# A change to a kernel

A Trainium2 kernel in raw Bass. Each change is traced through the code before it is run; then its result is given, and at the end why.

## The inputs

The reference program's inputs, by name, type and shape:

~~~text
x: float32 [16, 128, 256]
ctx_2048: float32 [16, 128, 256]
L0_attn_norm1_w: float32 [256]
L0_attn_left_W: float32 [256, 256]
L0_attn_left_b: float32 [256]
L0_attn_right_W: float32 [256, 256]
L0_attn_right_b: float32 [256]
L0_attn_conv_w: float32 [4, 256]
L0_attn_conv_b: float32 [256]
L0_attn_ga_W: float32 [256, 256]
L0_attn_ga_b: float32 [256]
L0_attn_gx_W: float32 [256, 256]
L0_attn_gx_b: float32 [256]
L0_attn_a_param: float32 [256]
L0_attn_out_W: float32 [256, 256]
L0_attn_out_b: float32 [256]
L0_attn_norm2_w: float32 [256]
L0_attn_up1_W: float32 [256, 768]
L0_attn_up1_b: float32 [768]
L0_attn_up2_W: float32 [256, 768]
L0_attn_up2_b: float32 [768]
L0_attn_down_W: float32 [768, 256]
L0_attn_down_b: float32 [256]
L0_xattn_ssm_kernel: float32 [16, 256]
L0_xattn_D: float32 [16]
L0_ffn_gate_w: float32 [64, 256]
L0_ffn_w_gate: float32 [64, 256, 176]
L0_ffn_w_up: float32 [64, 256, 176]
L0_ffn_w_down: float32 [64, 176, 256]
L0_ffn_sh_gate: float32 [352, 256]
L0_ffn_sh_up: float32 [352, 256]
L0_ffn_sh_down: float32 [256, 352]
~~~

## The kernel

This version passes the check below. Parts that the changes do not touch are left out, as marked.

~~~python
from contextlib import ExitStack
import concourse.bass as bass
from concourse import mybir
F32 = mybir.dt.float32
I32 = mybir.dt.int32
ALU = mybir.AluOpType
ACT = mybir.ActivationFunctionType
AX = mybir.AxisListType
P = 128
B, S, D = 16, 128, 256
T = B * S
C = D // P
G = 4
NB = B // G
TG = NB * S
F = 768
FJ = F // P
HD = 8
HEADS = S // HD
CH = 2 * HEADS
CH_DVE = 22
PAIRS = HD * (HD + 1) // 2
PW = PAIRS * NB
E, FE, CAP, TOPK = 64, 176, 64, 6
FH = FE // 2
FS = 352
FSC = [128, 128, 96]
EP = E // 2
RING = 8
DRING = 6
WRING = 12
ROW = D + E
YR = 4
NY = (T + P) * YR
NBLK = T // P
KW = P - 1 + D
DVE_SUMS = (3, 7, 11, 15)
PE_SUMS = tuple(b for b in range(NBLK) if b not in DVE_SUMS)
EPS_RMS, EPS_LN, LRU_C = 1e-8, 1e-5, 8.0
COLS = {}
for _name, _n in (("norm1", C), ("norm2", C), ("left_b", C), ("right_b", C), ("conv_b", C), ("conv_w", 4 * C),
                  ("ga_b", C), ("gx_b", C), ("a_param", C), ("up1_b", FJ), ("up2_b", FJ)):
    COLS[_name] = sum(n for _, n in COLS.values()), _n
NCOLS = sum(n for _, n in COLS.values())
DOFF = [sum(HD - k for k in range(d)) for d in range(HD)]
class Steps:
    def __init__(self, sem, per):
        self.sem, self.per = sem, per
    def begin(self, g):
        self.base, self.n = self.per * g, 0
    def did(self, ins):
        ins.then_inc(self.sem, 1)
        self.n += 1
        return self.base + self.n
    def end(self):
        assert self.n == self.per, (self.n, self.per)
class Shared:
    pass
def build(nc, x, ctx_in, cols_in, outb_in, downb_in, d_in, kpad_in, wlr_in, wg_in, wo_in, wup_in, wdn_in,
# ... lines 60 to 62 left out
        x, ctx_in, cols_in, outb_in, downb_in, d_in, kpad_in, wlr_in, wg_in
    v.wo_in, v.wup_in, v.wdn_in, v.wgate_in, v.wsh_in, v.wshd_in, v.wgu_in, v.wd_in, v.out = \
        wo_in, wup_in, wdn_in, wgate_in, wsh_in, wshd_in, wgu_in, wd_in, out
    v.rows_dram = nc.dram_tensor("rows_dram", (T + P, ROW), F32, kind="Internal").ap()
    v.taps_dram = nc.dram_tensor("taps_dram", (HEADS, KW), F32, kind="Internal").ap()
    v.y_dram = nc.dram_tensor("y_dram", (NY, D), F32, kind="Internal").ap()
    with ExitStack() as stack:
        def sb(name, shape, dt=F32):
            return stack.enter_context(nc.sbuf_tensor(name, shape, dt))
        def sem(name):
            return stack.enter_context(nc.semaphore(name))
        v.cols = sb("cols", [P, NCOLS])
        v.outb, v.downb = sb("outb", [P, D]), sb("downb", [P, D])
        v.d_sb = sb("d_sb", [HEADS, 1])
        v.ident = sb("ident", [P, P])
        v.ones = sb("ones", [P, NB * E])
        v.zeros = sb("zeros", [P, (YR - 1) * D])
        v.table = sb("table", [P, 1])
        v.eps_rms, v.eps_ln, v.one = sb("eps_rms", [P, 1]), sb("eps_ln", [P, 1]), sb("one", [P, 1])
        v.lru = sb("lru", [P, 3, C])
        v.tnum = sb("tnum", [P, NB])
        v.trash = sb("trash", [P, 1])
        v.yoff = sb("yoff", [P, EP])
        v.wsh = sb("wsh", [P, C, 2 * FS])
        v.wshd = sb("wshd", [P, len(FSC), D])
        v.wgate = sb("wgate", [P, C, E])
        v.x3T = sb("x3T", [P, C, TG])
        v.votes = sb("votes", [P, NB, E])
        v.cand = sb("cand", [E, CAP + TG])
        v.sgl = sb("sgl", [P, 2, TG])
        v.taps = v.sgl[0:HEADS, 0, 0:KW]
        v.shh = sb("shh", [P, len(FSC), TG])
        v.first = sb("first", [E, CAP])
        v.firstd = sb("firstd", [E, 2, CAP])
        v.idx_all = sb("idx_all", [P, EP], I32)
        v.y_all = sb("y_all", [P, EP], I32)
        v.prob = sb("prob", [P, EP])
        wextra = sb("wextra", [P, 2 * C * 2 * FE + 4 * D])
        wregion = sb("wregion", [P, 11264])
        at = [0]
        def take(n, region=None):
            v = (region or wregion)[:, at[0]:at[0] + n]
            at[0] += n
            return v
# ... lines 107 to 112 left out
        def expert_weights(n, region):
            wgu = [take(2 * C * 2 * FE, region).rearrange("p (e c n) -> p e c n", e=2, c=C) for _ in range(n)]
            wd = [take(2 * 2 * D, region).rearrange("p (e f n) -> p e f n", e=2, f=2) for _ in range(n)]
            return list(zip(wgu, wd))
        at[0] = 0
        w_ring = expert_weights(4, wregion)
        v.he = take(2 * FE).rearrange("p (k n) -> p k n", k=2)
        v.sge = take(2 * FE).rearrange("p (k n) -> p k n", k=2)
        v.heT = take(2 * 2 * P).rearrange("p (k f n) -> p k f n", k=2, f=2)
        at[0] = 0
        yin_w = take(NBLK // 2 * YR * D).rearrange("p (k n) -> p k n", k=NBLK // 2)
        hregion = sb("hregion", [P, 13400])
        at[0] = 0
        v.xin = take(NB * D, hregion).rearrange("p (b n) -> p b n", b=NB)
        v.xn = take(NB * D, hregion).rearrange("p (b n) -> p b n", b=NB)
        v.xT = take(C * TG, hregion).rearrange("p (c n) -> p c n", c=C)
        v.left = take(C * TG, hregion).rearrange("p (c n) -> p c n", c=C)
# ... lines 130 to 138 left out
        v.gl = take(2 * TG, hregion).rearrange("p (k n) -> p k n", k=2)
        at[0] = 0
        h_ring = expert_weights(4, hregion)
        v.xg = take(RING * ROW, hregion).rearrange("p (r n) -> p r n", r=RING)
        v.xgT = take(2 * C * P, hregion).rearrange("p (k c n) -> p k c n", k=2, c=C)
        at[0] = 0
        yin_h = take(NBLK // 2 * YR * D, hregion).rearrange("p (k n) -> p k n", k=NBLK // 2)
        v.yin = [yin_w[:, k, :] for k in range(NBLK // 2)] + [yin_h[:, k, :] for k in range(NBLK // 2)]
        v.ctxT = sb("ctxT", [P, C, S * NB])
        cregion = sb("cregion", [P, 11008])
        at[0] = 0
        v.kv = take(2 * C * 4 * PW, cregion).rearrange("p (k c h n) -> p k c h n", k=2, c=C, h=4)
        v.ycv = take(C * HEADS * PW, cregion).rearrange("p (c h n) -> p c h n", c=C, h=HEADS)
        v.hankel = v.ycv.rearrange("p c h n -> p (c h n)")[:, 0:HEADS * 2 * P].rearrange("p (h n) -> p h n", h=HEADS)
# ... lines 153 to 155 left out
        at[0] = 0
        v.ring = h_ring + w_ring + expert_weights(WRING - 9, cregion)
        v.dout = take(DRING * D, cregion).rearrange("p (r n) -> p r n", r=DRING)
        at[0] = 0
        v.fin = take(NBLK * D, cregion).rearrange("p (k n) -> p k n", k=NBLK)
        v.ysum = take(NBLK * D, cregion).rearrange("p (k n) -> p k n", k=NBLK)
        at[0] = 0
        v.ring = expert_weights(1, wextra) + v.ring
        v.x2 = sb("x2", [P, NB, D])
        v.u = sb("u", [P, NB, D])
        v.rows = sb("rows", [P, NB, ROW])
        v.logit = sb("logit", [P, NB, E])
        v.pp = sb("pp", [P, NB, E + 2])
        v.pr = sb("pr", [P, NB, E + 2])
        v.mask = sb("mask", [P, NB, E])
        v.m8 = sb("m8", [P, NB, 8])
        v.flip = v.mask[:, 0:2, :]
        st = sb("st", [P, 12, NB])
        v.bn = sb("bn", [P, 2, NB, 6])
# ... lines 175 to 180 left out
        v.tb = [stack.enter_context(nc.psum_tensor(f"tb{k}", [P, 512], F32)) for k in range(2)]
        v.mb = [stack.enter_context(nc.psum_tensor(f"mb{k}", [P, 512], F32)) for k in range(4)]
        v.kb = [stack.enter_context(nc.psum_tensor(f"kb{k}", [P, 512], F32)) for k in range(2)]
        names = """consts_in x_in ctx_in_s idn flip_s turned toep_s tables lru_s tnum_s shw_in zero_out
            w_lr w_gates w_out w_up w_down taps_in taps_s taps_out kv_ready conv_done conv_evac
            ss1_s rms1_s inv1_s xn_s x_tr xT_s lr_done left_s right_s cvs gates_done gate_s act_a th_s dve_h
            mult_s lr_s out_done xo_s xs_s x1_s ss2_s rms2_s x1n_s x1_tr x1T_s up_done gelu_s h_s down_done y_s
            lnA_s sdA_s x2_s x2_tr q_s qstep qpool o_tr u_s lnB_s sdB_s x3_s x3_tr x3T_s logit_done logit_read exp_s
            dve_r rows_s rows_out vote_tr voteT_s pick_s pickT_s idx_s shu_done shg_s shh_s shd_done sh_s sums_out
            prob_s yi_s trash_s g_tr gT_s gu_done sg_s he_s ht_done heT_s dn_done dout_s sum_pe sum_dve stats_s aggr_s fsd f_s out_s isA_s isB_s isF_s shF_s mx_s consts_s""".split()
        for n, count in (("wring", WRING), ("gat", RING), ("scat", DRING), ("y", NBLK)):
            names += [f"{n}{k}" for k in range(count)]
        v.s = {n: sem(n) for n in names}
        with nc.Block() as block:
            sync_program(nc, block, v)
            pool_program(nc, block, v)
# ... lines 197 to 199 left out
def col(v, name, k, p=P):
    o, n = COLS[name]
    assert k < n
    return v.cols[0:p, o + k:o + k + 1]
def conv_bank(v, h, head):
    if head and h >= 12:
        return (v.tb[0], v.tb[1], v.kb[1], v.mb[0])[h - 12]
    return v.mb[h % 4]
def wait(e, sem, value):
    if not (isinstance(value, int) and value <= 0):
        e.wait_ge(sem, value)
def wait_apart(e, v, sem, value):
    if not isinstance(value, int):
        value = e.to_reg(value)
        e.wait_ge(v.s["consts_s"], 1)
    e.wait_ge(sem, value)
def over_groups(e, step):
    step(0, None, None)
    step(1, 0, None)
    for g in range(2, G):
        step(g, g - 1, g - 2)
    step(None, G - 1, G - 2)
def sync_program(nc, block, v):
    s = v.s
    @block.sync
    def _(e):
        def load_x(g):
            if not (isinstance(g, int) and g == 0):
                wait_apart(e, v, s["xn_s"], 4 * g)
                wait(e, s["xo_s"], g)
                wait(e, s["xs_s"], 2 * g)
            e.dma_start(v.xin, v.x[bass.ds(g * NB, NB), :, :].rearrange("b s d -> s b d")).then_inc(s["x_in"], 16)
        def load_ctx(g):
            if not (isinstance(g, int) and g == 0):
                wait_apart(e, v, s["kv_ready"], 4 * g)
            e.dma_start(v.ctxT[:], v.ctx_in[bass.ds(g, 1)].rearrange("o p c n -> (o p) c n")).then_inc(s["ctx_in_s"], 16)
# ... lines 236 to 239 left out
        e.dma_start(v.wlr, v.wlr_in).then_inc(s["w_lr"], 16)
        e.dma_start(v.outb[:], v.outb_in.to_broadcast((P, D))).then_inc(s["consts_in"], 16)
        e.dma_start(v.downb[:], v.downb_in.to_broadcast((P, D))).then_inc(s["consts_in"], 16)
        e.dma_start(v.wg, v.wg_in).then_inc(s["w_gates"], 16)
        e.dma_start(v.wo, v.wo_in).then_inc(s["w_out"], 16)
# ... lines 245 to 250 left out
        k = v.taps_dram[0:HEADS, 0:1]
        e.dma_start(v.hankel, bass.AP(k.tensor, k.offset, [[1, P], [KW, HEADS], [1, 2 * P]])).then_inc(s["tables"], 16)
        for dst, src in ((v.wgate[:], v.wgate_in), (v.wsh[:], v.wsh_in), (v.wshd[:], v.wshd_in)):
            e.dma_start(dst, src).then_inc(s["shw_in"], 16)
        load_x(1)
        e.wait_ge(s["idn"], 1)
        yv = v.y_dram.rearrange("(b p k) d -> p b (k d)", p=P, k=YR)
        rest = (YR - 1) * D
        for k in range(4):
            e.dma_start(yv[:, 4 * k:4 * k + 4, D:], v.zeros[:, None, :].to_broadcast((P, 4, rest))).then_inc(s["zero_out"], 16)
        e.dma_start(yv[:, NBLK, 0:rest], v.zeros[:]).then_inc(s["zero_out"], 16)
        e.dma_start(yv[:, NBLK, rest:], v.zeros[:, 0:D]).then_inc(s["zero_out"], 16)
        load_ctx(1)
        for g in range(2, G):
            load_x(g)
            load_ctx(g)
        def load_pair(p, place, name):
            e.dma_start(place[0], v.wgu_in[p:p + 1].rearrange("o p e c n -> (o p) e c n")).then_inc(s[name], 16)
            e.dma_start(place[1][0:FH], v.wd_in[p:p + 1].rearrange("o p e f n -> (o p) e f n")).then_inc(s[name], 16)
        load_pair(0, v.ring[0], "wring0")
        e.wait_ge(s["x2_s"], 4 * G)
# ... lines 272 to 276 left out
        e.wait_ge(s["o_tr"], 2 * G)
        for p in range(9, WRING):
            load_pair(p, v.ring[p], f"wring{p}")
        for p in range(WRING, EP):
            e.wait_ge(s["dn_done"], p - WRING + 1)
            load_pair(p, v.ring[p % WRING], f"wring{p % WRING}")
        for r in range(DRING):
            e.wait_ge(s[f"scat{r}"], 16 * len(range(r, EP, DRING)))
        e.wait_ge(s["sums_out"], 16 * G)
        for b in range(NBLK):
            e.dma_start(v.yin[b], v.y_dram[b * P * YR:(b + 1) * P * YR, :].rearrange("(s k) d -> s (k d)", k=YR)).then_inc(s[f"y{b}"], 16)
        for b in range(NBLK):
            e.wait_ge(s["f_s"], b + 1)
            e.dma_start(v.out[b], v.fin[:, b, :]).then_inc(s["out_s"], 16)
        e.wait_ge(s["out_s"], 16 * NBLK)
HDVE = 12
RDVE = 9
QSTEPS = 2 * HD - 1
QPART = 3
PDVE = 17
LAG = 4
def pool_program(nc, block, v):
    s = v.s
    psteps = Steps(s["qpool"], QSTEPS)
    @block.gpsimd
    def _(e):
        e.memset(v.zeros[:], 0.0).then_inc(s["idn"], 1)
        e.memset(v.ident[:], 0.0).then_inc(s["idn"], 1)
        e.wait_ge(s["idn"], 2)
        e.affine_select(out=v.ident[:], in_=v.ident[:], compare_op=ALU.not_equal, fill=1.0, base=0,
                        pattern=[[-1, P]], channel_multiplier=1).then_inc(s["idn"], 1)
        e.memset(v.flip, 0.0).then_inc(s["flip_s"], 1)
        e.wait_ge(s["flip_s"], 1)
        e.affine_select(out=v.flip, in_=v.flip, compare_op=ALU.not_equal, fill=1.0, base=1 - P,
                        pattern=[[E, 2], [1, E]], channel_multiplier=1).then_inc(s["flip_s"], 1)
        e.iota(v.tnum[:], pattern=[[-S, NB]], base=4096, channel_multiplier=-1, allow_small_or_imprecise_dtypes=True)
        e.iota(v.trash[:], pattern=[[1, 1]], base=T, channel_multiplier=1,
               allow_small_or_imprecise_dtypes=True).then_inc(s["tnum_s"], 1)
        e.dma_start(v.rows_dram[T:T + P, :], v.zeros[:, 0:ROW]).then_inc(s["rows_out"], 16)
        e.wait_ge(s["consts_in"], 16 * 3)
        def products(gt, hb):
            wait(e, s["ctx_in_s"], 16 * gt + 16)
            wait(e, s["conv_done"], HEADS * gt + 4 * (hb - 1))
            cx = v.ctxT[:].rearrange("p c (h n) -> p c h n", h=HEADS)[:, :, 4 * hb:4 * hb + 4, :]
            for d in range(HD):
                n = (HD - d) * NB
                last = e.tensor_tensor(v.kv[:, hb % 2, :, :, DOFF[d] * NB:DOFF[d] * NB + n],
                                       cx[:, :, :, 0:n], cx[:, :, :, d * NB:d * NB + n], ALU.mult)
            last.then_inc(s["kv_ready"], 1)
        def step(gh, gt, gs):
            if gt is not None:
                if gh is not None:
                    wait(e, s["cvs"], 8 * gh + 8)
                products(gt, 2)
                products(gt, 3)
            if gs is not None:
                rows_out(gs)
            if gh is not None:
                wait(e, s["x_in"], 16 * gh + 16)
                if gt is not None:
                    wait(e, s["x1n_s"], 4 * gh)
                e.tensor_tensor(v.xo, v.xin, v.outb[:, None, :].to_broadcast((P, NB, D)), ALU.add)\
                    .then_inc(s["xo_s"], 1)
                if gt is not None:
                    wait(e, s["x2_s"], 4 * gh)
                e.tensor_tensor(v.xs, v.xin, v.downb[:, None, :].to_broadcast((P, NB, D)), ALU.add)\
                    .then_inc(s["xs_s"], 1)
                products(gh, 0)
                products(gh, 1)
                wait(e, s["x1_s"], 2 * gh + 2)
                wait(e, s["x1n_s"], 4 * gh + 4)
                wait(e, s["xs_s"], 2 * gh + 1)
                e.tensor_tensor(v.xs, v.xs, v.xo, ALU.add).then_inc(s["xs_s"], 1)
            if gt is not None:
                psteps.begin(gt)
                wait(e, s["conv_evac"], HEADS * gt + HEADS)
                wait(e, s["q_s"], 2 * gt + 2)
                for f in query_products(e, v, psteps, slice(CH_DVE, CH)):
                    f()
                psteps.end()
            if gs is not None:
                store_sums(gs)
        def rows_out(g):
            wait(e, s["rows_s"], g + 1)
            e.dma_start(v.rows_dram[bass.ds(g * TG, TG), :].rearrange("(b s) n -> s b n", s=S), v.rows[:])\
                .then_inc(s["rows_out"], 16)
        def store_sums(g):
            wait(e, s["sh_s"], 2 * g + 2)
            e.dma_start(v.y_dram.rearrange("(b s k) d -> s b k d", s=S, k=YR)[:, bass.ds(g * NB, NB), 0, :], v.u[:])\
                .then_inc(s["sums_out"], 16)
        over_groups(e, step)
        def gather(p):
            r = p % RING
            if p >= RING:
                e.wait_ge(s["g_tr"], p - RING + 1)
                e.wait_ge(s["prob_s"], p - RING + 1)
            e.indirect_dma_start(out=v.xg[:, r, :], out_offset=None, in_=v.rows_dram[:, :],
                                 in_offset=bass.IndirectOffsetOnAxis(ap=v.idx_all[:, p:p + 1], axis=0))\
                .then_inc(s[f"gat{r}"], 16)
        def scatter(p):
            r = p % DRING
            e.wait_ge(s["dout_s"], p + 1)
            if p >= 2:
                e.wait_ge(s[f"scat{(p - 2) % DRING}"], 16 * ((p - 2) // DRING) + 16)
            e.indirect_dma_start(out=v.y_dram[:, :], out_offset=bass.IndirectOffsetOnAxis(ap=v.y_all[:, p:p + 1], axis=0),
                                 in_=v.dout[:, r, :], in_offset=None, compute_op=ALU.add, oob_is_err=True)\
                .then_inc(s[f"scat{r}"], 16)
        rows_out(G - 1)
        e.wait_ge(s["rows_out"], 16 * (G + 1))
        e.wait_ge(s["idx_s"], 2)
        for p in range(RING):
            gather(p)
        store_sums(G - 1)
        e.wait_ge(s["yi_s"], 1)
        e.wait_ge(s["zero_out"], 16 * 6)
        e.wait_ge(s["sums_out"], 16 * G)
        for i in range(EP + LAG):
            if i + RING < EP:
                gather(i + RING)
            if i >= LAG:
                scatter(i - LAG)
def act_program(nc, block, v):
    s = v.s
    mb, kb = v.mb, v.kb
    @block.scalar
    def _(e):
        def softplus():
            o, n = COLS["a_param"]
            ap = v.cols[:, o:o + n]
            e.wait_ge(s["consts_in"], 16 * 3)
            e.activation(v.lru[:, 0], ap, ACT.Abs).then_inc(s["lru_s"], 1)
            e.wait_ge(s["lru_s"], 1)
            e.activation(v.lru[:, 0], v.lru[:, 0], ACT.Exp, scale=-1.0).then_inc(s["lru_s"], 1)
            e.wait_ge(s["lru_s"], 2)
            e.wait_ge(s["consts_s"], 1)
            e.activation(v.lru[:, 0], v.lru[:, 0], ACT.Ln, bias=v.one[:]).then_inc(s["lru_s"], 1)
            e.activation(v.lru[:, 2], ap, ACT.Relu).then_inc(s["lru_s"], 1)
        def silu_shared(g, f):
            n, bank = FSC[f], (mb[0], mb[2], kb[0])[f]
            wait(e, s["shu_done"], (g * len(FSC) + f) * 2 + 1)
            if f >= 2:
                wait(e, s["shh_s"], g * len(FSC) + f - 1)
            e.activation(v.sgl[0:n, f % 2, :], bank[0:n, :], ACT.Silu).then_inc(s["shg_s"], 1)
        def taps_turned(n0, banks):
            for n, bank in enumerate(banks):
                e.wait_ge(s["turned"], n0 + n + 1)
                e.activation(v.toep[:, 2 * (n0 + n):2 * (n0 + n) + 2, :], bank[:].rearrange("p (h n) -> p h n", h=2), ACT.Copy)\
                    .then_inc(s["toep_s"], 1)
        def step(gh, gt, gs):
            head, tail = gh is not None, gt is not None
            def conv_out(h):
                wait(e, s["conv_done"], HEADS * gt + h + 1)
                e.activation(v.ycv[:, :, h, :], conv_bank(v, h, head)[:, 0:C * PW].rearrange("p (c n) -> p c n", c=C), ACT.Copy)\
                    .then_inc(s["conv_evac"], 1)
            def mean_square(src, dst, name):
                for b in range(NB):
                    last = e.activation(v.xn[:, b, :], src[:, b, :], ACT.Square, accum_out=dst[:, b:b + 1])
                last.then_inc(s[name], 1)
# ... lines 435 to 521 left out
        def hidden_columns(p):
            e.wait_ge(s["ht_done"], p + 1)
            if p >= 2:
                e.wait_ge(s["dn_done"], p - 1)
            e.activation(v.heT[0:FH, p % 2], mb[2 + p % 2][0:FH, 0:2 * P].rearrange("p (f n) -> p f n", f=2), ACT.Copy)\
                .then_inc(s["heT_s"], 1)
        def row_columns(p):
            e.wait_ge(s["g_tr"], p + 1)
            if p >= 2:
                e.wait_ge(s["gu_done"], p - 1)
            e.activation(v.xgT[:, p % 2], v.tb[p % 2][:, 0:C * P].rearrange("p (c n) -> p c n", c=C), ACT.Copy)\
                .then_inc(s["gT_s"], 1)
        def gate(p):
            e.wait_ge(s["gu_done"], p + 1)
            if p >= 2:
                e.wait_ge(s["he_s"], p - 1)
            e.activation(v.sge[:, p % 2, :], mb[p % 2][:, 0:FE], ACT.Silu).then_inc(s["sg_s"], 1)
# ... lines 539 to 545 left out
        def deviation(b):
            e.wait_ge(s["aggr_s"], b + 1)
            e.activation(v.sdF[:, b:b + 1], v.mvF[:, b, 1:2], ACT.Sqrt, bias=v.eps_ln[:]).then_inc(s["fsd"], 1)
        def normalise(b):
            e.wait_ge(s["shF_s"], b + 1)
            e.activation(v.fin[:, b, :], block_sum(v, b), ACT.Identity, bias=v.shF[:, b:b + 1], scale=v.isF[:, b:b + 1])\
                .then_inc(s["f_s"], 1)
        for b in range(NBLK + 1):
            if b < NBLK:
                deviation(b)
            if b >= 1:
                normalise(b - 1)
def block_sum(v, b):
    if b in DVE_SUMS:
        return v.ysum[:, b, :]
    return (v.tb + v.mb + v.kb)[PE_SUMS.index(b) % 8][:, 0:D]
def pe_program(nc, block, v):
    s = v.s
    tb, mb, kb = v.tb, v.mb, v.kb
    @block.tensor
    def _(e):
        def transposes(src, k, done, banks=tb):
            for b in range(2):
                for c in range(C):
                    last = e.transpose(banks[k][:, (b * C + c) * P:(b * C + c + 1) * P], src[:, 2 * k + b, c * P:(c + 1) * P],
                                       v.ident[:])
            last.then_inc(s[done], 1)
        def dense(bank, w, n0, rhs, done):
            for c in range(C):
                last = e.matmul(bank, w[:, c, n0:n0 + P], rhs[:, c, :], start=(c == 0), stop=(c == C - 1))
            last.then_inc(s[done], 1)
        def keep_clock(bank, n):
            for _ in range(n):
                e.matmul(bank[:], v.ident[:], v.zeros[:, 0:512], start=True, stop=True)
        e.wait_ge(s["idn"], 3)
        keep_clock(mb[0], 8)
        NF = len(FSC)
# ... lines 583 to 598 left out
        def votes_by_expert(g):
            for b in range(NB):
                last = e.transpose(kb[0][0:E, b * S:(b + 1) * S], v.votes[:, b, :], v.ident[:])
            last.then_inc(s["vote_tr"], 1)
        def turn_taps(n0, banks):
            for n, bank in enumerate(banks):
                e.matmul(bank[:], v.flip, v.hankel[:, 2 * (n0 + n):2 * (n0 + n) + 2, :], start=True, stop=True).then_inc(s["turned"], 1)
# ... lines 606 to 616 left out
            def features(g):
                wait(e, s["xn_s"], 4 * g + 4)
                for k in range(2):
                    transposes(v.xn, k, "x_tr", mb)
# ... lines 621 to 822 left out
        def down(p):
            wd = v.ring[p % WRING][1]
            e.wait_ge(s["heT_s"], p + 1)
            if p >= 2:
                e.wait_ge(s["dout_s"], p - 1)
            for f in range(2):
                for x in range(2):
                    last = e.matmul(kb[p % 2][x * CAP:(x + 1) * CAP, 0:D], v.heT[0:FH, p % 2, f, x * CAP:(x + 1) * CAP],
                                    wd[0:FH, x, f, :], start=(f == 0), stop=(f == 1))
            last.then_inc(s["dn_done"], 1)
        for i in range(EP + 3):
            if i < EP:
# ... lines 835 to 839 left out
            if 2 <= i <= EP + 1:
                hidden_turned(i - 2)
        e.wait_ge(s["dout_s"], EP)
        for n, b in enumerate(PE_SUMS):
            if n >= 8:
                e.wait_ge(s["f_s"], PE_SUMS[n - 8] + 1)
            e.wait_ge(s[f"y{b}"], 16)
            for k in range(YR):
                last = e.matmul(block_sum(v, b), v.ident[:], v.yin[b][:, k * D:(k + 1) * D], start=(k == 0), stop=(k == YR - 1))
            last.then_inc(s["sum_pe"], 1)
def query_products(e, v, steps, part):
    n_part = part.stop - part.start
    WIDE = HD * NB
    y = v.ycv.rearrange("p c h n -> p (c h) n")[:, part]
    q = v.q.rearrange("p c h n -> p (c h) n")[:, part]
    acc = v.acc.rearrange("p c h n -> p (c h) n")[:, part]
    tmp = v.tmp[:, :, part]
    def pair_of(ap, at, step, n):
        return bass.AP(ap.tensor, ap.offset + at, [list(ap.ap[0]), [step, 2], list(ap.ap[-2]), [1, n]])
    def both(d, low):
        n = (HD - d) * NB
        lo = tmp[:, low]
        hop = (CH * WIDE) * (1 - 2 * low)
        yd = y[:, :, DOFF[d] * NB:DOFF[d] * NB + n]
        wait(e, steps.sem, steps.base + steps.n)
        steps.did(e.tensor_tensor(pair_of(lo, d * NB, hop - d * NB, n), pair_of(q, 0, d * NB, n), pair_of(yd, 0, 0, n), ALU.mult))
    def diagonal():
        steps.did(e.tensor_tensor(acc, q, y[:, :, 0:WIDE], ALU.mult))
    def middle():
        d = HD // 2
        n = d * NB
        yd = y[:, :, DOFF[d] * NB:DOFF[d] * NB + n]
        wait(e, steps.sem, steps.base + steps.n)
        steps.did(e.tensor_tensor(pair_of(tmp[:, 0], n, -n, n), pair_of(q, 0, n, n), pair_of(yd, 0, 0, n), ALU.mult))
    def add(t, behind):
        wait(e, steps.sem, steps.base + steps.n - behind)
        steps.did(e.tensor_tensor(acc, acc, tmp[:, t], ALU.add))
    parts = [diagonal]
    for d in range(1, HD // 2):
        parts += [lambda d=d: both(d, 1), lambda d=d: both(HD - d, 0), lambda: add(0, 0), lambda: add(1, 0)]
    parts += [middle, lambda: add(0, 0)]
    assert len(parts) == QSTEPS
    return parts
def dve_program(nc, block, v):
    s = v.s
    tb, mb, kb = v.tb, v.mb, v.kb
    hsteps, rsteps, qsteps = Steps(s["dve_h"], HDVE), Steps(s["dve_r"], RDVE), Steps(s["qstep"], QSTEPS)
    psteps = Steps(s["pick_s"], PDVE)
    NF = len(FSC)
    @block.vector
    def _(e):
        e.memset(v.eps_rms[:], EPS_RMS)
        e.memset(v.eps_ln[:], EPS_LN)
        e.memset(v.one[:], 1.0)
        e.memset(v.ones[:], 1.0)
        e.memset(v.pp[:], 2.0)
        e.memset(v.rtv[:, :, :, 0:3], 0.0)
        e.memset(v.cand[:], 0.0)
        for x in range(2):
            for k in range(2):
                last = e.memset(v.yoff[x * CAP:(x + 1) * CAP, k::2], float(2 * k + x))
        last.then_inc(s["consts_s"], 1)
        e.wait_ge(s["consts_s"], 1)
        e.wait_ge(s["tnum_s"], 1)
        e.wait_ge(s["taps_in"], 32)
        e.tensor_tensor(v.taps[:, P - 1:P], v.taps[:, P - 1:P], v.d_sb[:], ALU.add).then_inc(s["taps_s"], 1)
        def norm_apply(dst, src, inv, done):
            for b in range(NB):
                e.tensor_scalar(dst[:, b, :], src[:, b, :], inv[:, b:b + 1], None, ALU.mult).then_inc(s[done], 1)
        def feature_copy(k, name, done, banks=tb):
            for c in range(C):
                e.tensor_scalar(v.xT[:, c, k * 2 * S:(k + 1) * 2 * S].rearrange("p (b s) -> p b s", b=2),
                                banks[k][:].rearrange("p (b c s) -> p b c s", b=2, c=C)[:, :, c, :],
                                col(v, name, c), None, ALU.mult).then_inc(s[done], 1)
        def votes_in(g):
            psteps.begin(g)
            wait(e, s["vote_tr"], g + 1)
            e.tensor_copy(v.cand[:, CAP:], kb[0][0:E, :]).then_inc(s["voteT_s"], 1)
            wait_apart(e, v, s["voteT_s"], g + 1)
        def rounds(a, b):
# ... lines 920 to 926 left out
        def keep_first():
            wait(e, psteps.sem, psteps.base + psteps.n)
            psteps.did(e.tensor_copy(v.cand[:, 0:CAP], v.first[:]))
            psteps.end()
        def shared_rows(g, f):
            n, bank = FSC[f], (mb[1], mb[3], kb[1])[f]
            wait(e, s["shg_s"], NF * g + f + 1)
            wait(e, s["shu_done"], (NF * g + f) * 2 + 2)
            e.tensor_tensor(v.shh[0:n, f, :], bank[0:n, :], v.sgl[0:n, f % 2, :], ALU.mult).then_inc(s["shh_s"], 1)
        def shared_sums(g):
            for k in range(2):
                wait(e, s["shd_done"], 2 * g + k + 1)
                e.tensor_tensor(v.u[:, 2 * k:2 * k + 2, :], kb[k][:].rearrange("p (b n) -> p b n", b=2),
                                v.rows[:, 2 * k:2 * k + 2, 0:D], ALU.add).then_inc(s["sh_s"], 1)
        def top_six(g):
            r, sem_r = rsteps, rsteps.sem
            wait(e, s["exp_s"], g + 1)
            n = r.did(e.tensor_reduce(v.sm, v.logit[:], AX.X, ALU.add))
            wait(e, sem_r, n)
            n = r.did(e.reciprocal(v.sm, v.sm))
            wait(e, sem_r, n)
            pv = v.pp[:, :, 2:]
            n = r.did(e.tensor_tensor(pv, v.logit[:], v.sm[:, :, None].to_broadcast((P, NB, E)), ALU.mult))
            wait_apart(e, v, sem_r, n)
            for b in range(NB):
                last = e.max(v.m8[:, b, :], v.pp[:, b, :])
            n = r.did(last)
            e.tensor_copy(v.rows[:, :, D:], pv).then_inc(s["rows_s"], 1)
            wait_apart(e, v, sem_r, n)
            for b in range(NB):
                last = e.match_replace(v.pr[:, b, :], v.m8[:, b, :], v.pp[:, b, :], -1.0)
            n = r.did(last)
            wait(e, sem_r, n)
            n = r.did(e.tensor_scalar(v.mask[:], v.pr[:, :, 2:], 0.0, None, ALU.is_lt))
            wait(e, sem_r, n)
            n = r.did(e.tensor_tensor(v.votes[:], v.mask[:],
                                      v.tnum[:, :, None].to_broadcast((P, NB, E)), ALU.mult))
            wait(e, sem_r, n)
            r.did(e.tensor_scalar(v.tnum[:], v.tnum[:], float(-TG), None, ALU.add))
            r.end()
        def step(gh, gt, gs):
            head, tail = gh is not None, gt is not None
            def norm_one(g):
                wait(e, s["rms1_s"], g + 1)
                e.reciprocal(v.inv1, v.rms1).then_inc(s["inv1_s"], 1)
                wait(e, s["inv1_s"], g + 1)
                norm_apply(v.xn, v.xin, v.inv1, "xn_s")
            def features(g):
                for k in range(2):
                    wait(e, s["x_tr"], 2 * g + k + 1)
                    feature_copy(k, "norm1", "xT_s", mb)
# ... lines 978 to 981 left out
            if tail:
                wait(e, s["sdA_s"], gt + 1)
                e.reciprocal(v.isA, v.sdA).then_inc(s["isA_s"], 1)
                wait(e, s["isA_s"], gt + 1)
                for b in range(NB):
                    e.tensor_scalar(v.x2[:, b, :], v.xs[:, b, :], v.mv[:, 0, b, 0:1], v.isA[:, b:b + 1],
# ... lines 988 to 1100 left out
            if tail:
                qsteps.end()
                rsteps.begin(gt)
                if gs is not None:
                    wait(e, s["sums_out"], 16 * gs + 16)
                for k in range(2):
                    wait(e, s["o_tr"], 2 * gt + k + 1)
                    e.tensor_tensor(v.u[:, 2 * k:2 * k + 2, :], tb[k][:].rearrange("p (b n) -> p b n", b=2),
                                    v.x2[:, 2 * k:2 * k + 2, :], ALU.add).then_inc(s["u_s"], 1)
                wait(e, s["u_s"], 2 * gt + 2)
                for b in range(NB):
# ... lines 1112 to 1114 left out
                for b in range(NB):
                    last = e.bn_aggr(v.mv[:, 1, b, :], v.bn[:, 1, b, :])
                last.then_inc(s["lnB_s"], 1)
                wait(e, s["sdB_s"], gt + 1)
                e.reciprocal(v.isB, v.sdB).then_inc(s["isB_s"], 1)
                wait(e, s["isB_s"], gt + 1)
                wait(e, s["rows_out"], 16 * gt + 16)
                for b in range(NB):
                    e.tensor_scalar(v.rows[:, b, 0:D], v.u[:, b, :], v.mv[:, 1, b, 0:1], v.isB[:, b:b + 1],
                                    ALU.subtract, ALU.mult).then_inc(s["x3_s"], 1)
            def residual(k):
                wait(e, s["down_done"], 2 * gh + k + 1)
                wait(e, s["xs_s"], 2 * gh + 2)
                e.tensor_tensor(v.xs[:, 2 * k:2 * k + 2, :], kb[k][:].rearrange("p (b n) -> p b n", b=2),
                                v.xs[:, 2 * k:2 * k + 2, :], ALU.add).then_inc(s["y_s"], 1)
                wait(e, s["y_s"], 2 * gh + k + 1)
                for b in range(2 * k, 2 * k + 2):
# ... lines 1132 to 1143 left out
                e.tensor_reduce(v.mx, lg, AX.X, ALU.max).then_inc(s["mx_s"], 1)
# ... lines 1145 to 1168 left out
def epilogue(nc, e, v, last_sums):
    s = v.s
    tb, mb, kb = v.tb, v.mb, v.kb
    e.wait_ge(s["pickT_s"], 1)
    for x in range(2):
        rows = slice(x * CAP, (x + 1) * CAP)
        e.tensor_scalar(v.idx_all[rows, 0:EP], tb[0][rows, x:E:2], v.trash[rows], None, ALU.min).then_inc(s["idx_s"], 1)
    e.wait_ge(s["idx_s"], 2)
    e.scalar_tensor_tensor(out=v.y_all[:], in0=v.idx_all[:], scalar=float(YR), in1=v.yoff[:], op0=ALU.mult, op1=ALU.add)\
        .then_inc(s["yi_s"], 1)
    last_sums()
    def chances(p):
        r = p % RING
        e.wait_ge(s[f"gat{r}"], 16 * (p // RING) + 16)
        for x in range(2):
            last = e.tensor_copy(v.prob[x * CAP:(x + 1) * CAP, p:p + 1],
                                 v.xg[x * CAP:(x + 1) * CAP, r, D + 2 * p + x:D + 2 * p + x + 1])
        last.then_inc(s["prob_s"], 1)
    def hidden(p):
        e.wait_ge(s["sg_s"], p + 1)
        if p >= 2:
            e.wait_ge(s["ht_done"], p - 1)
        e.tensor_tensor(v.he[:, p % 2, :], mb[p % 2][:, FE:2 * FE], v.sge[:, p % 2, :], ALU.mult).then_inc(s["he_s"], 1)
    def weighted(p):
        e.wait_ge(s["dn_done"], p + 1)
        if p >= DRING:
            e.wait_ge(s[f"scat{p % DRING}"], 16 * (p // DRING))
        e.wait_ge(s["prob_s"], p + 1)
        e.tensor_scalar(v.dout[:, p % DRING, :], kb[p % 2][:, 0:D], v.prob[:, p:p + 1], None, ALU.mult)\
            .then_inc(s["dout_s"], 1)
    for i in range(EP + LAG):
        if i < EP:
            chances(i)
        if i >= LAG:
            weighted(i - LAG)
        if 1 <= i <= EP:
            hidden(i - 1)
    def statistics(b):
        if b in DVE_SUMS:
            e.wait_ge(s[f"y{b}"], 16)
            e.tensor_reduce(block_sum(v, b), v.yin[b].rearrange("p (k d) -> p d k", k=YR), AX.X, ALU.add).then_inc(s["sum_dve"], 1)
            e.wait_ge(s["sum_dve"], DVE_SUMS.index(b) + 1)
        else:
            e.wait_ge(s["sum_pe"], PE_SUMS.index(b) + 1)
        e.bn_stats(v.bnF[:, b, :], block_sum(v, b)).then_inc(s["stats_s"], 1)
    def spread(b):
        e.wait_ge(s["stats_s"], b + 1)
        e.bn_aggr(v.mvF[:, b, :], v.bnF[:, b, :]).then_inc(s["aggr_s"], 1)
    def scales(b):
        e.wait_ge(s["fsd"], b + 1)
        e.reciprocal(v.isF[:, b:b + 1], v.sdF[:, b:b + 1]).then_inc(s["isF_s"], 1)
    def shifts(b):
        e.wait_ge(s["isF_s"], b + 1)
        e.scalar_tensor_tensor(out=v.shF[:, b:b + 1], in0=v.mvF[:, b, 0:1], scalar=-1.0, in1=v.isF[:, b:b + 1],
                               op0=ALU.mult, op1=ALU.mult).then_inc(s["shF_s"], 1)
    for b in range(NBLK + 1):
        if b < NBLK:
# ... lines 1226 to 1232 left out
def _by_chunk(np_, a):
    return np_.ascontiguousarray(a.reshape(-1, P, a.shape[-1]).transpose(1, 0, 2))
def kernel(**inputs):
# ... lines 1236 to 1267 left out
    for name, w in arrays.items():
        w = _np.ascontiguousarray(w)
        feeds[f"in_{name}_dram"] = w
        args.append(nc.dram_tensor(f"in_{name}_dram", w.shape, _mybir.dt.from_np(w.dtype), kind="ExternalInput").ap())
    args.append(nc.dram_tensor("out_0_dram", (B, S, D), F32, kind="ExternalOutput").ap())
# ... lines 1273 to 1276 left out
~~~

## The check

Each version is built for the chip and then run in the instruction-level simulator with its race detector on. The run must end, and the outputs must be finite and agree with the reference within bounds. A version can fail by a data race, a semaphore race, a deadlock, NaN or inf, wrong values, a read of memory that it has not written, or a refusal by the build. The simulator fills memory that was never written with NaN and refuses most reads of bytes that still belong to an earlier tile.

## Change 1, to the kernel above

~~~diff
--- before.py
+++ after.py
@@ -29,13 +29,14 @@
 RING = 8
 DRING = 6
 WRING = 12
-ROW = D + E
-YR = 4
-NY = (T + P) * YR
+ROW = D + 2 * E
+NY = T * TOPK
+HALF = TOPK * D // 2
 NBLK = T // P
 KW = P - 1 + D
 DVE_SUMS = (3, 7, 11, 15)
-PE_SUMS = tuple(b for b in range(NBLK) if b not in DVE_SUMS)
+POOL_SUMS = (2, 9)
+PE_SUMS = tuple(b for b in range(NBLK) if b not in DVE_SUMS + POOL_SUMS)
 EPS_RMS, EPS_LN, LRU_C = 1e-8, 1e-5, 8.0
 COLS = {}
 for _name, _n in (("norm1", C), ("norm2", C), ("left_b", C), ("right_b", C), ("conv_b", C), ("conv_w", 4 * C),
@@ -66,6 +67,7 @@
     v.rows_dram = nc.dram_tensor("rows_dram", (T + P, ROW), F32, kind="Internal").ap()
     v.taps_dram = nc.dram_tensor("taps_dram", (HEADS, KW), F32, kind="Internal").ap()
     v.y_dram = nc.dram_tensor("y_dram", (NY, D), F32, kind="Internal").ap()
+    v.u_dram = nc.dram_tensor("u_dram", (T, D), F32, kind="Internal").ap()
     with ExitStack() as stack:
         def sb(name, shape, dt=F32):
             return stack.enter_context(nc.sbuf_tensor(name, shape, dt))
@@ -76,13 +78,14 @@
         v.d_sb = sb("d_sb", [HEADS, 1])
         v.ident = sb("ident", [P, P])
         v.ones = sb("ones", [P, NB * E])
-        v.zeros = sb("zeros", [P, (YR - 1) * D])
+        v.zeros = sb("zeros", [P, HALF])
         v.table = sb("table", [P, 1])
         v.eps_rms, v.eps_ln, v.one = sb("eps_rms", [P, 1]), sb("eps_ln", [P, 1]), sb("one", [P, 1])
         v.lru = sb("lru", [P, 3, C])
         v.tnum = sb("tnum", [P, NB])
         v.trash = sb("trash", [P, 1])
-        v.yoff = sb("yoff", [P, EP])
+        v.ybase = sb("ybase", [P, NB])
+        v.far = sb("far", [P, E])
         v.wsh = sb("wsh", [P, C, 2 * FS])
         v.wshd = sb("wshd", [P, len(FSC), D])
         v.wgate = sb("wgate", [P, C, E])
@@ -96,7 +99,7 @@
         v.firstd = sb("firstd", [E, 2, CAP])
         v.idx_all = sb("idx_all", [P, EP], I32)
         v.y_all = sb("y_all", [P, EP], I32)
-        v.prob = sb("prob", [P, EP])
+        v.place = sb("place", [P, EP, 2])
         wextra = sb("wextra", [P, 2 * C * 2 * FE + 4 * D])
         wregion = sb("wregion", [P, 11264])
         at = [0]
@@ -120,7 +123,7 @@
         v.sge = take(2 * FE).rearrange("p (k n) -> p k n", k=2)
         v.heT = take(2 * 2 * P).rearrange("p (k f n) -> p k f n", k=2, f=2)
         at[0] = 0
-        yin_w = take(NBLK // 2 * YR * D).rearrange("p (k n) -> p k n", k=NBLK // 2)
+        yin_w = take(7 * TOPK * D).rearrange("p (k n) -> p k n", k=7)
         hregion = sb("hregion", [P, 13400])
         at[0] = 0
         v.xin = take(NB * D, hregion).rearrange("p (b n) -> p b n", b=NB)
@@ -142,8 +145,8 @@
         v.xg = take(RING * ROW, hregion).rearrange("p (r n) -> p r n", r=RING)
         v.xgT = take(2 * C * P, hregion).rearrange("p (k c n) -> p k c n", k=2, c=C)
         at[0] = 0
-        yin_h = take(NBLK // 2 * YR * D, hregion).rearrange("p (k n) -> p k n", k=NBLK // 2)
-        v.yin = [yin_w[:, k, :] for k in range(NBLK // 2)] + [yin_h[:, k, :] for k in range(NBLK // 2)]
+        yin_h = take(8 * TOPK * D, hregion).rearrange("p (k n) -> p k n", k=8)
+        v.yin = [yin_w[:, k, :] for k in range(7)] + [yin_h[:, k, :] for k in range(8)]
         v.ctxT = sb("ctxT", [P, C, S * NB])
         cregion = sb("cregion", [P, 11008])
         at[0] = 0
@@ -159,12 +162,15 @@
         at[0] = 0
         v.fin = take(NBLK * D, cregion).rearrange("p (k n) -> p k n", k=NBLK)
         v.ysum = take(NBLK * D, cregion).rearrange("p (k n) -> p k n", k=NBLK)
+        v.yin.append(take(TOPK * D, cregion))
+        v.yu = v.fin
         at[0] = 0
         v.ring = expert_weights(1, wextra) + v.ring
         v.x2 = sb("x2", [P, NB, D])
         v.u = sb("u", [P, NB, D])
         v.rows = sb("rows", [P, NB, ROW])
         v.logit = sb("logit", [P, NB, E])
+        v.cum = sb("cum", [P, NB, E])
         v.pp = sb("pp", [P, NB, E + 2])
         v.pr = sb("pr", [P, NB, E + 2])
         v.mask = sb("mask", [P, NB, E])
@@ -187,7 +193,7 @@
             mult_s lr_s out_done xo_s xs_s x1_s ss2_s rms2_s x1n_s x1_tr x1T_s up_done gelu_s h_s down_done y_s
             lnA_s sdA_s x2_s x2_tr q_s qstep qpool o_tr u_s lnB_s sdB_s x3_s x3_tr x3T_s logit_done logit_read exp_s
             dve_r rows_s rows_out vote_tr voteT_s pick_s pickT_s idx_s shu_done shg_s shh_s shd_done sh_s sums_out
-            prob_s yi_s trash_s g_tr gT_s gu_done sg_s he_s ht_done heT_s dn_done dout_s sum_pe sum_dve stats_s aggr_s fsd f_s out_s isA_s isB_s isF_s shF_s mx_s consts_s""".split()
+            place_s yi_s far_s u_in pool_f sum_pool g_tr gT_s gu_done sg_s he_s ht_done heT_s dn_done dout_s sum_pe sum_dve stats_s aggr_s fsd f_s out_s isA_s isB_s isF_s shF_s mx_s consts_s""".split()
         for n, count in (("wring", WRING), ("gat", RING), ("scat", DRING), ("y", NBLK)):
             names += [f"{n}{k}" for k in range(count)]
         v.s = {n: sem(n) for n in names}
@@ -254,12 +260,11 @@
             e.dma_start(dst, src).then_inc(s["shw_in"], 16)
         load_x(1)
         e.wait_ge(s["idn"], 1)
-        yv = v.y_dram.rearrange("(b p k) d -> p b (k d)", p=P, k=YR)
-        rest = (YR - 1) * D
-        for k in range(4):
-            e.dma_start(yv[:, 4 * k:4 * k + 4, D:], v.zeros[:, None, :].to_broadcast((P, 4, rest))).then_inc(s["zero_out"], 16)
-        e.dma_start(yv[:, NBLK, 0:rest], v.zeros[:]).then_inc(s["zero_out"], 16)
-        e.dma_start(yv[:, NBLK, rest:], v.zeros[:, 0:D]).then_inc(s["zero_out"], 16)
+        yv = v.y_dram.rearrange("(b p k) d -> p b (k d)", p=P, k=TOPK)
+        for k in range(8):
+            for h in range(2):
+                e.dma_start(yv[:, 2 * k:2 * k + 2, h * HALF:(h + 1) * HALF], v.zeros[:, None, :].to_broadcast((P, 2, HALF)))\
+                    .then_inc(s["zero_out"], 16)
         load_ctx(1)
         for g in range(2, G):
             load_x(g)
@@ -280,17 +285,19 @@
         for p in range(WRING, EP):
             e.wait_ge(s["dn_done"], p - WRING + 1)
             load_pair(p, v.ring[p % WRING], f"wring{p % WRING}")
+        e.wait_ge(s["sums_out"], 16 * G)
+        e.wait_ge(s["dn_done"], 2 * WRING)
+        e.dma_start(v.yu, v.u_dram.rearrange("(b s) d -> s b d", s=P)).then_inc(s["u_in"], 16)
         for r in range(DRING):
             e.wait_ge(s[f"scat{r}"], 16 * len(range(r, EP, DRING)))
-        e.wait_ge(s["sums_out"], 16 * G)
         for b in range(NBLK):
-            e.dma_start(v.yin[b], v.y_dram[b * P * YR:(b + 1) * P * YR, :].rearrange("(s k) d -> s (k d)", k=YR)).then_inc(s[f"y{b}"], 16)
+            e.dma_start(v.yin[b], v.y_dram[b * P * TOPK:(b + 1) * P * TOPK, :].rearrange("(s k) d -> s (k d)", k=TOPK)).then_inc(s[f"y{b}"], 16)
         for b in range(NBLK):
             e.wait_ge(s["f_s"], b + 1)
             e.dma_start(v.out[b], v.fin[:, b, :]).then_inc(s["out_s"], 16)
         e.wait_ge(s["out_s"], 16 * NBLK)
 HDVE = 12
-RDVE = 9
+RDVE = 12
 QSTEPS = 2 * HD - 1
 QPART = 3
 PDVE = 17
@@ -310,9 +317,15 @@
         e.affine_select(out=v.flip, in_=v.flip, compare_op=ALU.not_equal, fill=1.0, base=1 - P,
                         pattern=[[E, 2], [1, E]], channel_multiplier=1).then_inc(s["flip_s"], 1)
         e.iota(v.tnum[:], pattern=[[-S, NB]], base=4096, channel_multiplier=-1, allow_small_or_imprecise_dtypes=True)
+        e.iota(v.ybase[:], pattern=[[TOPK * S - TOPK, NB]], base=0, channel_multiplier=TOPK,
+               allow_small_or_imprecise_dtypes=True)
         e.iota(v.trash[:], pattern=[[1, 1]], base=T, channel_multiplier=1,
                allow_small_or_imprecise_dtypes=True).then_inc(s["tnum_s"], 1)
-        e.dma_start(v.rows_dram[T:T + P, :], v.zeros[:, 0:ROW]).then_inc(s["rows_out"], 16)
+        e.dma_start(v.rows_dram[T:T + P, 0:D], v.zeros[:, 0:D]).then_inc(s["rows_out"], 16)
+        e.memset(v.far[:], float(4 * NY)).then_inc(s["far_s"], 1)
+        e.wait_ge(s["far_s"], 1)
+        for k in range(2):
+            e.dma_start(v.rows_dram[T:T + P, D + k * E:D + (k + 1) * E], v.far[:]).then_inc(s["rows_out"], 16)
         e.wait_ge(s["consts_in"], 16 * 3)
         def products(gt, hb):
             wait(e, s["ctx_in_s"], 16 * gt + 16)
@@ -362,39 +375,48 @@
                 .then_inc(s["rows_out"], 16)
         def store_sums(g):
             wait(e, s["sh_s"], 2 * g + 2)
-            e.dma_start(v.y_dram.rearrange("(b s k) d -> s b k d", s=S, k=YR)[:, bass.ds(g * NB, NB), 0, :], v.u[:])\
-                .then_inc(s["sums_out"], 16)
+            e.dma_start(v.u_dram.rearrange("(b s) d -> s b d", s=S)[:, bass.ds(g * NB, NB), :], v.u[:]).then_inc(s["sums_out"], 16)
         over_groups(e, step)
         def gather(p):
             r = p % RING
             if p >= RING:
                 e.wait_ge(s["g_tr"], p - RING + 1)
-                e.wait_ge(s["prob_s"], p - RING + 1)
+                e.wait_ge(s["place_s"], p - RING + 1)
             e.indirect_dma_start(out=v.xg[:, r, :], out_offset=None, in_=v.rows_dram[:, :],
                                  in_offset=bass.IndirectOffsetOnAxis(ap=v.idx_all[:, p:p + 1], axis=0))\
                 .then_inc(s[f"gat{r}"], 16)
         def scatter(p):
             r = p % DRING
             e.wait_ge(s["dout_s"], p + 1)
-            if p >= 2:
-                e.wait_ge(s[f"scat{(p - 2) % DRING}"], 16 * ((p - 2) // DRING) + 16)
+            e.wait_ge(s["yi_s"], p + 1)
             e.indirect_dma_start(out=v.y_dram[:, :], out_offset=bass.IndirectOffsetOnAxis(ap=v.y_all[:, p:p + 1], axis=0),
-                                 in_=v.dout[:, r, :], in_offset=None, compute_op=ALU.add, oob_is_err=True)\
+                                 in_=v.dout[:, r, :], in_offset=None, bounds_check=NY - 1, oob_is_err=False)\
                 .then_inc(s[f"scat{r}"], 16)
         rows_out(G - 1)
-        e.wait_ge(s["rows_out"], 16 * (G + 1))
+        e.wait_ge(s["rows_out"], 16 * (G + 3))
         e.wait_ge(s["idx_s"], 2)
         for p in range(RING):
             gather(p)
         store_sums(G - 1)
-        e.wait_ge(s["yi_s"], 1)
-        e.wait_ge(s["zero_out"], 16 * 6)
-        e.wait_ge(s["sums_out"], 16 * G)
+        e.wait_ge(s["zero_out"], 16 * 16)
         for i in range(EP + LAG):
             if i + RING < EP:
                 gather(i + RING)
             if i >= LAG:
                 scatter(i - LAG)
+        def added(ins):
+            ins.then_inc(s["pool_f"], 1)
+        for n, b in enumerate(POOL_SUMS):
+            y, o = v.yin[b], block_sum(v, b)
+            e.wait_ge(s[f"y{b}"], 16)
+            e.wait_ge(s["u_in"], 16)
+            added(e.tensor_tensor(y[:, 0:HALF], y[:, 0:HALF], y[:, HALF:2 * HALF], ALU.add))
+            e.wait_ge(s["pool_f"], 3 * n + 1)
+            added(e.tensor_tensor(y[:, 0:D], y[:, 0:D], y[:, D:2 * D], ALU.add))
+            e.wait_ge(s["pool_f"], 3 * n + 2)
+            added(e.tensor_tensor(o, y[:, 0:D], y[:, 2 * D:3 * D], ALU.add))
+            e.wait_ge(s["pool_f"], 3 * n + 3)
+            e.tensor_tensor(o, o, v.yu[:, b, :], ALU.add).then_inc(s["sum_pool"], 1)
 def act_program(nc, block, v):
     s = v.s
     mb, kb = v.mb, v.kb
@@ -556,7 +578,7 @@
             if b >= 1:
                 normalise(b - 1)
 def block_sum(v, b):
-    if b in DVE_SUMS:
+    if b in DVE_SUMS + POOL_SUMS:
         return v.ysum[:, b, :]
     return (v.tb + v.mb + v.kb)[PE_SUMS.index(b) % 8][:, 0:D]
 def pe_program(nc, block, v):
@@ -844,8 +866,10 @@
             if n >= 8:
                 e.wait_ge(s["f_s"], PE_SUMS[n - 8] + 1)
             e.wait_ge(s[f"y{b}"], 16)
-            for k in range(YR):
-                last = e.matmul(block_sum(v, b), v.ident[:], v.yin[b][:, k * D:(k + 1) * D], start=(k == 0), stop=(k == YR - 1))
+            e.wait_ge(s["u_in"], 16)
+            e.matmul(block_sum(v, b), v.ident[:], v.yu[:, b, :], start=True, stop=False)
+            for k in range(TOPK):
+                last = e.matmul(block_sum(v, b), v.ident[:], v.yin[b][:, k * D:(k + 1) * D], start=False, stop=(k == TOPK - 1))
             last.then_inc(s["sum_pe"], 1)
 def query_products(e, v, steps, part):
     n_part = part.stop - part.start
@@ -895,10 +919,7 @@
         e.memset(v.pp[:], 2.0)
         e.memset(v.rtv[:, :, :, 0:3], 0.0)
         e.memset(v.cand[:], 0.0)
-        for x in range(2):
-            for k in range(2):
-                last = e.memset(v.yoff[x * CAP:(x + 1) * CAP, k::2], float(2 * k + x))
-        last.then_inc(s["consts_s"], 1)
+        e.memset(v.table[:], 0.0).then_inc(s["consts_s"], 1)
         e.wait_ge(s["consts_s"], 1)
         e.wait_ge(s["tnum_s"], 1)
         e.wait_ge(s["taps_in"], 32)
@@ -951,7 +972,7 @@
             for b in range(NB):
                 last = e.max(v.m8[:, b, :], v.pp[:, b, :])
             n = r.did(last)
-            e.tensor_copy(v.rows[:, :, D:], pv).then_inc(s["rows_s"], 1)
+            e.tensor_copy(v.rows[:, :, D::2], pv)
             wait_apart(e, v, sem_r, n)
             for b in range(NB):
                 last = e.match_replace(v.pr[:, b, :], v.m8[:, b, :], v.pp[:, b, :], -1.0)
@@ -961,8 +982,17 @@
             wait(e, sem_r, n)
             n = r.did(e.tensor_tensor(v.votes[:], v.mask[:],
                                       v.tnum[:, :, None].to_broadcast((P, NB, E)), ALU.mult))
+            m = r.did(e.tensor_tensor_scan(v.cum[:].rearrange("p b n -> p (b n)"), v.ones[:],
+                                           v.mask[:].rearrange("p b n -> p (b n)"), 0.0, ALU.mult, ALU.add))
             wait(e, sem_r, n)
             r.did(e.tensor_scalar(v.tnum[:], v.tnum[:], float(-TG), None, ALU.add))
+            wait(e, sem_r, m)
+            n = r.did(e.tensor_tensor(v.cum[:], v.cum[:], v.mask[:], ALU.subtract))
+            wait(e, sem_r, n)
+            e.tensor_tensor(v.rows[:, :, D + 1::2], v.cum[:], v.ybase[:, :, None].to_broadcast((P, NB, E)), ALU.add)\
+                .then_inc(s["rows_s"], 1)
+            wait(e, s["rows_s"], g + 1)
+            r.did(e.tensor_scalar(v.ybase[:], v.ybase[:], float(TOPK * TG), None, ALU.add))
             r.end()
         def step(gh, gt, gs):
             head, tail = gh is not None, gt is not None
@@ -1174,16 +1204,16 @@
         rows = slice(x * CAP, (x + 1) * CAP)
         e.tensor_scalar(v.idx_all[rows, 0:EP], tb[0][rows, x:E:2], v.trash[rows], None, ALU.min).then_inc(s["idx_s"], 1)
     e.wait_ge(s["idx_s"], 2)
-    e.scalar_tensor_tensor(out=v.y_all[:], in0=v.idx_all[:], scalar=float(YR), in1=v.yoff[:], op0=ALU.mult, op1=ALU.add)\
-        .then_inc(s["yi_s"], 1)
     last_sums()
     def chances(p):
         r = p % RING
         e.wait_ge(s[f"gat{r}"], 16 * (p // RING) + 16)
         for x in range(2):
-            last = e.tensor_copy(v.prob[x * CAP:(x + 1) * CAP, p:p + 1],
-                                 v.xg[x * CAP:(x + 1) * CAP, r, D + 2 * p + x:D + 2 * p + x + 1])
-        last.then_inc(s["prob_s"], 1)
+            last = e.tensor_copy(v.place[x * CAP:(x + 1) * CAP, p, :],
+                                 v.xg[x * CAP:(x + 1) * CAP, r, D + 4 * p + 2 * x:D + 4 * p + 2 * x + 2])
+        last.then_inc(s["place_s"], 1)
+        e.wait_ge(s["place_s"], p + 1)
+        e.tensor_copy(v.y_all[:, p:p + 1], v.place[:, p, 1:2]).then_inc(s["yi_s"], 1)
     def hidden(p):
         e.wait_ge(s["sg_s"], p + 1)
         if p >= 2:
@@ -1193,8 +1223,8 @@
         e.wait_ge(s["dn_done"], p + 1)
         if p >= DRING:
             e.wait_ge(s[f"scat{p % DRING}"], 16 * (p // DRING))
-        e.wait_ge(s["prob_s"], p + 1)
-        e.tensor_scalar(v.dout[:, p % DRING, :], kb[p % 2][:, 0:D], v.prob[:, p:p + 1], None, ALU.mult)\
+        e.wait_ge(s["place_s"], p + 1)
+        e.tensor_scalar(v.dout[:, p % DRING, :], kb[p % 2][:, 0:D], v.place[:, p, 0:1], None, ALU.mult)\
             .then_inc(s["dout_s"], 1)
     for i in range(EP + LAG):
         if i < EP:
@@ -1206,8 +1236,14 @@
     def statistics(b):
         if b in DVE_SUMS:
             e.wait_ge(s[f"y{b}"], 16)
-            e.tensor_reduce(block_sum(v, b), v.yin[b].rearrange("p (k d) -> p d k", k=YR), AX.X, ALU.add).then_inc(s["sum_dve"], 1)
-            e.wait_ge(s["sum_dve"], DVE_SUMS.index(b) + 1)
+            n = 2 * DVE_SUMS.index(b)
+            e.tensor_reduce(block_sum(v, b), v.yin[b].rearrange("p (k d) -> p d k", k=TOPK), AX.X, ALU.add).then_inc(s["sum_dve"], 1)
+            e.wait_ge(s["sum_dve"], n + 1)
+            e.wait_ge(s["u_in"], 16)
+            e.tensor_tensor(block_sum(v, b), block_sum(v, b), v.yu[:, b, :], ALU.add).then_inc(s["sum_dve"], 1)
+            e.wait_ge(s["sum_dve"], n + 2)
+        elif b in POOL_SUMS:
+            e.wait_ge(s["sum_pool"], POOL_SUMS.index(b) + 1)
         else:
             e.wait_ge(s["sum_pe"], PE_SUMS.index(b) + 1)
         e.bn_stats(v.bnF[:, b, :], block_sum(v, b)).then_inc(s["stats_s"], 1)
~~~

### Trace

1. The hunks in order.
 - Constants: ROW 320 to 384, NY 8704 to 12288, HALF 768, and POOL_SUMS (2, 9) leaves ten PE sums.
 - New DRAM `u_dram`. New SBUF `ybase`, `far`, `cum`, `place`; `yoff` and `prob` go.
 - `yin` becomes 7 + 8 + 1 blocks of 1536, and `yu` aliases `fin`.
 - New semaphores `place_s`, `far_s`, `u_in`, `pool_f`, `sum_pool`.
 - Sync: 16 zero DMAs instead of 6, one `u_in` load, wider `y` loads.
 - Pool: a `ybase` iota, a `far` memset, three trash-row DMAs on `rows_out` instead of one, bounded scatter without add, two block sums.
 - PE: seven matmuls per sum.
 - DVE: scan, subtract, place add and `ybase` step; RDVE 9 to 12; `chances` makes `y_all`; `statistics` adds `yu`.

2. Regions.
 - `wregion`: 7*1536 = 10752 of 11264. `hregion`, yin: 8*1536 = 12288 of 13400.
 - A ring pair is 1408 + 1024 = 2432 words. Four pairs give 9728, `xg` adds 3072, `xgT` adds 512: 13312 of 13400.
 - `cregion`: fin 0..4096, ysum 4096..8192, yin[15] 8192..9728 of 11008.
 All fit.

3. SBUF total, in bytes per partition.
 - The four regions are 45056 + 53600 + 44032 + 9728 = 152416.
 - The other large printed buffers come to 57920, and the small ones, with `far` 256 and `place` 256, to about 1504. That is about 211840 against about 208 KiB.
 - Left-out lines 175 to 180 allocate further small buffers. About 768 for `bnF`, `mvF`, `mv` and the final scales would still fit. The exact total cannot be formed, so no refusal is established.

4. Is the place index right?
 - `match_replace` on eight maxima, two of them the 2.0 columns, leaves six marks per token.
 - The scan runs on through four blocks, so block b starts at 6b.
 - `ybase` at b, partition p is 762b + 6p. The sum is 6(128b + p) + rank, with rank 0..5 after subtracting the mask.
 - Block 0, p=0 gives 0..5; block 3, p=127 gives 2286 + 762 + 18 + rank = 3066..3071, the last of 4*128*6 = 3072.
 - The group step adds 6*512 = 3072. The last group ends at 12287 = NY-1.
 Unique and in range.

5. Do trash rows behave?
 - `far` is 49152, above `bounds_check=NY - 1` with `oob_is_err=False`.
 - The features of those rows are zero, so the finite factor 49152 multiplies zero. Nothing from them is meant to land in `y_dram`.
 - The column for pair p, half x is D+4p+2x, matching `D::2` and `D + 1::2` for expert 2p+x.
 Unfilled slots keep the zero fill, awaited by `16 * 16`.

6. Step count. The printed old `top_six` has eight `did` calls against 9, so one lies in a left-out part. The change adds scan, subtract and `ybase`: three, and 12 = 9 + 3. In the scan, `ones` is 256 wide and so is the mask. `m` and `n` are waited on before use.

7. Does the `yu` load hit live weights? Slots 9, 10, 11 sit in `cregion` and serve pairs 9..11 and 21..23. `e.wait_ge(s["dn_done"], 2 * WRING)` requires 24, so pair 23 is done. `dout` starts at 7296, above fin's 4096. `fin[b]` is written only after the `sum` to `stats` to `shF` chain that has read `yu[b]`. The Pool sums use SBUF operands only and wait on `pool_f` between dependent steps. This place is ordered.

8. Now `rows_out`. Before, one trash DMA gave 16, and group g's store took the count to 16*(g+2). Now three trash DMAs give 48:
 `e.dma_start(v.rows_dram[T:T + P, 0:D], ...).then_inc(s["rows_out"], 16)` and twice `v.far[:]` with `.then_inc(s["rows_out"], 16)`.
 The gather wait was raised to `16 * (G + 3)`. Which other wait uses this semaphore? DVE, before writing `v.rows`: `wait(e, s["rows_out"], 16 * gt + 16)`. No hunk touches it.

9. Values by hand.
 - gt=0: the wait asks 16, with three unordered DMAs worth 48 able to supply it. The first can finish alone, or partial counts of several can make 16. Pool waits on `far_s` only for the memset; no printed line makes it wait for one trash DMA before issuing the next.
 - gt=1: the wait asks 32, and 48 from trash rows alone meets it. Before the change it required trash plus group 0's store.
 - gt=2: asks 48, again met without any group store.
 - gt=3: asks 64, which group 0's store can supply although group 2's is the one needed.
 The DMA page of the Trainium skill warns of exactly this: with two DMAs in flight on one semaphore, a threshold can be filled by increments of another DMA.

10. Does another edge cover the group-1 overwrite of `v.rows`?
 - In step(2,1,0) Pool issues `rows_out(0)`, later `store_sums(0)`.
 - DVE waits `sums_out` 16*gs+16 = 16 before the `u` writes, then the `rows_out` wait, then writes `v.rows[:, b, 0:D]`.
 - The `sums_out` increment belongs to another DMA, and the skill tells authors to wait on the first DMA's own semaphore, since placement on one queue does not order DMAs. Its strongly ordered increment helps per engine, but gives no completion count for `rows_out(0)`.
 So a read/write race on `v.rows` follows at gt=1. Correction to any view that the count is merely loose at gt=0: there `v.rows` has no pending store, so the gt=0 defect concerns the semaphore alone.

11. Remaining places. The scatters drop their p-2 wait, but places are unique, so writes are disjoint. `yi_s` and `place_s` are counted per p. `DVE_SUMS` waits 2n+1 and 2n+2 match two increments each. PE starts a bank with `start=True` on the `yu` matmul and accumulates six more. `u_dram` is fully stored before `sums_out` reaches 64. The `v.table` memset is new on DVE; its other users are in left-out lines.

12. Weighing. The arithmetic and regions hold. The unaltered DVE wait on `rows_out` no longer matches the three starting DMAs. It is met first at gt=0, where a wait for 16 can be satisfied by different unordered increments, on every schedule. The data race on `v.rows` comes a group later from the same cause and is the second choice. The forecast is a semaphore race.

Verdict before the run: it fails with a semaphore race (chance of passing: 6 in 100).

### Result

The version failed with a semaphore race.

~~~text
SemaphoreRace: DVE (I-3891) waits for semaphore $173 rows_out >= 16, which can be met by Pool (I-267) (incremented it to 16) and also by Pool (I-271) (incremented it to 48): on hardware the wait may pass after either.
~~~

## Trying a fix

Steps 8 and 9 found it: DVE's wait for 16 on `rows_out` can be met by Pool's I-267 (to 16) or I-271 (to 48). A repair must count all three starting DMAs, so the threshold becomes `16 * gt + 48`; the `16 * (G + 3)` wait already does.

~~~diff
--- before.py
+++ after.py
@@ -1149,5 +1149,5 @@
                 e.reciprocal(v.isB, v.sdB).then_inc(s["isB_s"], 1)
                 wait(e, s["isB_s"], gt + 1)
-                wait(e, s["rows_out"], 16 * gt + 16)
+                wait(e, s["rows_out"], 16 * gt + 48)
                 for b in range(NB):
                     e.tensor_scalar(v.rows[:, b, 0:D], v.u[:, b, :], v.mv[:, 1, b, 0:1], v.isB[:, b:b + 1],
~~~

The wait now asks 48, 64, 80 and 96: three trash DMAs plus every store of earlier groups. Group gt's own store needs `rows_s`, which DVE raises after this wait, so it cannot supply the count, and no deadlock arises. The same count orders `v.rows` from group 1 on. Remaining risks lie later: unordered scatters, the wider `yin` regions, and left-out users of `dve_r` or `v.table`. The printed lines order the first two, so a pass is likelier. Chance of passing: 77 in 100.

The patched version passed the check.

The run confirms that the one-line patch clears the report, on the simulator and not on a chip. It cures the fault, giving up only that DVE's first `v.rows` write may start before all trash DMAs finish. "A repair must count all three" is too strong: the trash DMAs could take a semaphore of their own. "The printed lines order the first two" is false for scatters: without the p-2 wait a scatter is ordered only after the one six places before it, through `dout`; closer ones stay unordered, safe by disjoint places. `dve_r` and `v.table` were guesses at left-out lines.

## Why change 1 failed

For a wait for at least a count, an increment that it did not count is safe when it is ordered after the wait, or after the increments that were counted. The DMA page of the Trainium skill gives the reason to care: two DMAs in flight on one semaphore can fill each other's count.

Before the change one trash DMA gave 16, and group g's store took the count to 16*(g+2). So `16 * gt + 16` meant that group gt-1 had been stored, and the next store came after the wait, because it needs `rows_s` from DVE.

At gt=0 the wait for 16 counts one trash DMA, and the increments of the other two are ordered neither after the wait nor after the counted ones: that is the reported race. No store is pending on `v.rows` there, so that wait alone spoils nothing. From gt=1 the count no longer guards `v.rows` against the store of group gt-1; only the earlier `sums_out` wait, on a later DMA of the same Pool queue, stands between them. Whether a chip would store wrong rows was not run.

The trace in hindsight. Steps 8 and 9 decided it, and their values for gt=0 to 3 hold. So do the places 6*(128b+p)+rank with the last at 12287, and the region sums 13312 and 9728. Step 10 goes too far where it says that a race on `v.rows` follows at gt=1. The `sums_out` wait needs all 16 increments of `store_sums(0)`, which Pool issues after `rows_out(0)`, and within one ring a later packet's write comes after an earlier packet's read. Step 12 repeats that data race and is wrong in the same way. In the patched version the threshold of 64 at gt=1 also needs group 0's store. Step 3 left the space total open because of left-out allocations; the failing version built and ran as far as the race, and the patched version keeps the same buffers and passed, so space is settled. Step 6's ninth `did` rested on left-out lines; the patched version keeps RDVE 12 and its run reached the end, which settles it.

To carry over. When DMAs are added to a semaphore that already has waiters, recompute every wait on that semaphore on every engine, not only the one beside the edit, and check whether unordered increments can meet each threshold.
